# Hot/cold embedding, causal attention and top-2 mixture-of-experts layer

A Trainium2 kernel in raw Bass, and a series of changes to it. Each change is traced through the code, then its result is given.

The kernel sums one-hot products into a table in `bank(0)`, turns token ids into hot and cold row numbers, gathers the embedding rows and normalizes them into `xnT`. Attention then runs in units of four heads and one sequence: the tensor engine writes negated scores into a pair of PSUM banks, the vector engine takes each row's minimum, the scalar engine exponentiates, and the turned probabilities are multiplied with `v_unit`. The sync queue builds `q_stack` and `k_stack` for a unit by DMA from parts that the Pool engine splits, and a mixture-of-experts stage follows. Every engine has its own instruction stream, and all ordering between them is by explicit semaphores, several of which start at `HEAD` = 16. PSUM bits set by matmuls decide whether a later `start=False` matmul adds or overwrites.

## The inputs

The reference program's inputs, by name, type and shape:

~~~text
x: int32 [2, 1024]
L0_tok_hot_token_ids: int32 [8000]
L0_tok_hot_emb_w: float32 [8000, 512]
L0_tok_cold_emb_w: float32 [24000, 128]
L0_tok_proj_w: float32 [512, 128]
L0_attn_w_project: float32 [1536, 512]
L0_attn_w_out: float32 [512, 512]
L0_ffn_Wr: float32 [16, 512]
L0_ffn_bias: float32 [16]
L0_ffn_Wg: float32 [16, 512, 256]
L0_ffn_Wu: float32 [16, 512, 256]
L0_ffn_Wd: float32 [16, 256, 512]
L0_ffn_sWg: float32 [512, 256]
L0_ffn_sWu: float32 [512, 256]
L0_ffn_sWd: float32 [256, 512]
~~~

## The kernel

This version passes the check below. Parts that the changes do not touch are left out, as marked.

~~~python
from contextlib import ExitStack
import concourse.bass as bass
from concourse import mybir
F32 = mybir.dt.float32
F32R = mybir.dt.float32r
BF16 = mybir.dt.bfloat16
I32 = mybir.dt.int32
U32 = mybir.dt.uint32
ALU = mybir.AluOpType
ACT = mybir.ActivationFunctionType
AX = mybir.AxisListType
P = 128
VOCAB, NUM_HOT, NUM_COLD = 32000, 8000, 24000
BATCH, SEQ, D = 2, 1024, 512
T = BATCH * SEQ
NT = T // P
KC = D // P
LATENT = 128
HEADS, HD = 16, 32
GROUPS, GH = HEADS // 4, 4
ATT_SCALE = float(HD) ** -0.5
QT = SEQ // P
LN_EPS = 1e-5
E, TOPK, FF = 16, 2, 256
W_EPS = 1e-9
HI = VOCAB // 256
HOT_P, HOT_C = 125, 64
SKIP = 100000.0
TILES = TOPK * T // P + E - 1
WRING = 4
LAG = 4
SPLIT0 = 5
SLOT_RING = 6
SLOT0 = 6
FILL0 = NT // BATCH + 3
PSLOTS = 2
GATHER_AHEAD = 4
ZERO_PARTS = 4
class Chain:
    def __init__(self, eng, sem, start=0):
        self.eng, self.sem, self.n = eng, sem, start
    def __call__(self, ins):
        ins.then_inc(self.sem, 1)
        self.n = self.n + 1
        self.eng.wait_ge(self.sem, self.n)
def build(nc, a, out):
    ctx = ExitStack()
    with ctx:
        def sb(name, shape, dt=F32, where=ctx):
            return where.enter_context(nc.sbuf_tensor(name, shape, dt))
        def sem(name):
            return ctx.enter_context(nc.semaphore(name))
        ident = sb("ident", [P, P])
        ident_bf = sb("ident_bf", [P, P], BF16)
        tri_bf = sb("tri_bf", [P, P], BF16)
        ones_bf = sb("ones_bf", [P, P], BF16)
        mask_row = sb("mask_row", [P, QT * P], BF16)
        iota_bf = sb("iota_bf", [P, 256], BF16)
        half_neg = sb("half_neg", [P, 1])
        iota_e = sb("iota_e", [P, E])
        iota_p128 = sb("iota_p128", [P, T // P])
        iota_j = sb("iota_j", [P, TILES])
        iota_f = sb("iota_f", [P, P])
        tok_no1 = sb("tok_no1", [P, NT])
        upto_e = sb("upto_e", [P, E, E])
        psum = ctx.enter_context(nc.psum_tensor("psum", [P, 8, 512], F32))
        def bank(i, n=1):
            return psum[:, i:i + n, :].rearrange("p a n -> p (a n)")
        xn2_dram = nc.dram_tensor("xn2_scratch", [T, D], F32, kind="Internal").ap()
        h_dram = nc.dram_tensor("h_scratch", [T, D], F32, kind="Internal").ap()
        xnT = sb("xnT", [P, KC, T])
        tok_ctx = ExitStack()
        tk = lambda name, shape, dt=F32: sb(name, shape, dt, tok_ctx)
        oh_hi = tk("oh_hi", [HOT_P, HOT_C, HI], BF16)
        oh_hi_row = tk("oh_hi_row", [HOT_P, HOT_C, HI], BF16)
        oh_lo = tk("oh_lo", [HOT_P, HOT_C, 256], BF16)
        row_over_chunk = tk("row_over_chunk", [HOT_P, HOT_C])
        hot_ids = tk("hot_ids", [HOT_P, HOT_C], I32)
        tok_ids = tk("tok_ids", [P, NT], I32)
        hot_f = tk("hot_f", [HOT_P, HOT_C])
        hot_wrap = tk("hot_wrap", [HOT_P, HOT_C])
        hot_hi = tk("hot_hi", [HOT_P, HOT_C])
        hot_lo = tk("hot_lo", [HOT_P, HOT_C])
# ... lines 84 to 102 left out
        hot_no = tk("hot_no", [P, NT])
        tmp_a = tk("tmp_a", [P, NT])
        tmp_b = tk("tmp_b", [P, NT])
        hot_row = tk("hot_row", [P, NT], I32)
        cold_row = tk("cold_row", [P, NT], I32)
        projT = tk("projT", [LATENT, D])
        tk("stack_room", [P, HOT_C * 256 - HOT_C * 2], BF16)
        hot_all = tk("hot_all", [P, NT, D])
        cold_all = tk("cold_all", [P, NT, LATENT])
        hot_vec = [hot_all[:, i, :] for i in range(NT)]
        cold_lat = [cold_all[:, i, :] for i in range(NT)]
        cold_T = tk("cold_T", [P, 2, P])
        stats = tk("stats", [P, 2, 6])
# ... lines 116 to 197 left out
        slot_pad = sb("slot_pad", [P, TILES])
        slot_out = sb("slot_out", [P, TILES], I32)
        pad_row = sb("pad_row", [P, 1])
        w_gu = attnT[:, :].rearrange("p (s k n) -> p s k n", s=WRING, k=KC)
        s_dve2 = sem("dve_router_step")
        s_passed = sem("pool_waits_passed")
        s_dpassed = sem("dve_waits_passed")
        s_moec = sem("router_constants_ready")
        s_wo = sem("output_weights_loaded")
        s_wohi = sem("output_weights_high_ready")
        s_wolo = sem("output_weights_low_ready")
        s_athi = sem("attention_tile_high_ready")
        s_atlo = sem("attention_tile_low_ready")
# ... lines 211 to 271 left out
        s_pool = sem("pool_step")
        s_dve = sem("dve_step")
        s_act = sem("act_step")
        s_ohhi = sem("hot_onehot_hi_ready")
        s_ohlo = sem("hot_onehot_lo_ready")
        s_row = sem("hot_row_part_ready")
        s_ratio = sem("row_over_chunk_ready")
        s_tok = sem("token_ids_loaded")
        s_table = sem("table_summed")
        s_seen = sem("seen_counted")
        s_zero = sem("gather_buffers_zeroed")
        s_zeros = sem("zero_row_ready")
        s_base = sem("base_summed")
        s_tab = sem("tables_ready")
# ... lines 286 to 304 left out
        BATCHES = 4
        PER = NT // BATCHES
        HEAD = 16
        STACKED = 16 * 8 * GH
        STEPS = QT * GH
        FILLS = 6
        def turned_banks(i):
            return 1 if i < 4 else 2
        def copier(i, h, k):
            return "dve" if k else "act"
        banks = [(i, h, k) for i in range(QT) for h in range(GH) for k in range(turned_banks(i))]
        UB = len(banks)
        UCOPY = {e: sum(copier(*x) == e for x in banks) for e in ("act", "dve")}
        def bank_no(i, h, k):
            return banks.index((i, h, k))
        def copies(e, upto):
            return sum(copier(*x) == e for x in banks[:upto])
        def wait_bank_free(pe, u, n):
# ... lines 323 to 325 left out
            e = copier(*x)
            pe.wait_ge(s_Ca if e == "act" else s_Cd, HEAD + v * UCOPY[e] + copies(e, m % UB + 1))
        def load_w(sp, g):
            sp.dma_start(w_unit[:, :, :], a["wqkv"][g] if isinstance(g, int) else
                         a["wqkv"][bass.ds(g, 1), :, :, :].rearrange("o p k n -> (o p) k n")).then_inc(s_w, 16)
        def stack(sp, u, b, sides=(0, 1), first=False):
            if not first:
                sp.wait_ge(s_S, HEAD + (u - 1) * STEPS)
            for side in sides:
                st = (q_stack, k_stack)[side][b]
                sp.wait_ge(s_lo, HEAD + 4 * u + 2 * side + 2)
                for r in range(4):
                    low = r % 2 if side == 0 else r // 2
                    src = part_lo if low else part_hi
                    for h in range(GH):
                        sp.dma_start(st[32 * r:32 * r + 32, h, :].bitcast(F32),
                                     src[32 * h:32 * h + 32, side, :].bitcast(F32)).then_inc(s_stack[b], 16)
        def att_sp(sp):
            def group(g, last):
                stack(sp, 2 * g + 1, 1)
                if not last:
                    sp.wait_ge(s_fill, HEAD + 2 * FILLS * (g + 1))
                    load_w(sp, g + 1)
                    stack(sp, 2 * g + 2, 0)
            with sp.Fori(0, GROUPS - 1) as g:
                group(g, False)
            group(GROUPS - 1, True)
        def passed(pool):
            pool.sem_inc(s_passed, 1)
        def split_part(pool, u, b, side, half, loaded):
            c = slice(half * 512, half * 512 + 512)
            pool.wait_ge(s_fact if side == 0 else s_fdve, HEAD + 3 * u + half + 1)
            if loaded is not None:
                pool.wait_ge(s_stack[1 - b], loaded)
# ... lines 360 to 365 left out
            def split(u, b, loaded):
                for side in range(2):
                    for half in range(2):
                        split_part(pool, u, b, side, half, loaded)
            def group(g, last):
                split(2 * g + 1, 1, STACKED * (g + 1))
                if not last:
                    split(2 * g + 2, 0, STACKED * (g + 1))
# ... lines 374 to 376 left out
        def fill_evac(eng, who, u, f, b):
            src = bank(7)
            n = HEAD + FILLS * u + f + 1
            if f in (0, 1) and who == "act":
                eng.wait_ge(s_fill, n)
                eng.wait_ge(s_lo, HEAD + 4 * u + (f if f else -2))
                eng.activation(full[:, 0, :], src, ACT.Copy, scale=-ATT_SCALE).then_inc(s_fact, 1)
            if f in (2, 3) and who == "dve":
                eng.wait_ge(s_fill, n)
                eng.wait_ge(s_lo, HEAD + 4 * u + (3 if f == 3 else 0))
                eng.tensor_copy(full[:, 1, :], src).then_inc(s_fdve, 1)
            if f in (4, 5) and who == ("act", "dve")[f - 4]:
                eng.wait_ge(s_fill, n)
                eng.wait_ge(s_PV, HEAD + (u - 1) * QT)
                dst = v_unit[b][:, 4 * (f - 4):4 * (f - 4) + 4, :].rearrange("p a n -> p (a n)")
                if who == "act":
                    eng.copy(dst, src).then_inc(s_fact, 1)
                else:
                    eng.tensor_copy(dst, src).then_inc(s_fdve, 1)
        def fill_piece(pe, u, b, f, k, loads):
            if k == 0:
                pe.wait_ge(s_w, loads)
                copied, count = ((s_fdve, 0), (s_fact, 1), (s_fact, 2), (s_fdve, 1), (s_fdve, 2), (s_fact, 3))[f]
                pe.wait_ge(copied, HEAD + 3 * u + count)
            if f < 4:
                side, half = f // 2, f % 2
                t0 = b * SEQ + half * 512
                mm = pe.matmul(bank(7), w_unit[:, k, side * P:(side + 1) * P], xnT[:, k, t0:t0 + 512],
                               start=(k == 0), stop=(k == KC - 1), skip_group_check=True)
            else:
                t0 = b * SEQ + ((f - 4) * 4 + k) * P
# ... lines 408 to 412 left out
        def att_pe(pe):
            def scores(u, b, n):
                i, h = n // GH, n % GH
                pe.wait_ge(s_E, HEAD + u * STEPS + n - 1)
                dst = bank(2 * (n % 2), 2)
                qs = q_stack[b][:, h, i * P:(i + 1) * P]
                for c0 in range(0, (i + 1) * P, 512):
                    c1 = min(max((i + 1) * P, c0 + 256), c0 + 512)
                    mm = pe.matmul(dst[:, c0:c1], qs, k_stack[b][:, h, c0:c1], start=True, stop=True)
                mm.then_inc(s_S, 1)
            def turn(u, n):
                i, h = n // GH, n % GH
                pe.wait_ge(s_E, HEAD + u * STEPS + n + 1)
                for k in range(turned_banks(i)):
                    m = bank_no(i, h, k)
                    wait_bank_free(pe, u, m)
                    for j in range(4 * k, min(4 * k + 4, i + 1)):
                        mm = pe.transpose(bank(4 + m % 2)[:, (j - 4 * k) * P:(j - 4 * k + 1) * P],
                                          probs[n % PSLOTS][:, j * P:(j + 1) * P], ident[:, :])
                    mm.then_inc(s_T, 1)
            def heads(u, b, i):
                last = bank_no(i, GH - 1, turned_banks(i) - 1) + 1
                for e, s in (("act", s_Ca), ("dve", s_Cd)):
                    pe.wait_ge(s, HEAD + u * UCOPY[e] + copies(e, last))
                pe.wait_ge(s_AT, HEAD + u * QT + i)
                for j in range(i + 1):
                    for h in range(GH):
                        pe.matmul(bank(6)[32 * h:32 * h + 32, 0:P], v_unit[b][:, j, 32 * h:32 * h + 32],
                                  probsT[i % 2][:, h, j * P:(j + 1) * P], start=(j == 0), stop=(j == i))
                pe.wait_ge(s_Z, HEAD + u * QT + i + 1)
                pe.transpose(bank(6)[:, P:2 * P], z_inv[:, i % 2, :, :].rearrange("p h d -> p (h d)"),
                             ident[:, :]).then_inc(s_PV, 1)
            def unit(u, b, g, prev, nxt):
                for n in range(STEPS):
# ... lines 447 to 461 left out
            def first_scores(u, b, g):
                pe.wait_ge(s_stack[b], STACKED * (g + 1))
                pe.wait_ge(s_fact, HEAD + 3 * u + 3)
                pe.wait_ge(s_fdve, HEAD + 3 * u + 3)
                scores(u, b, 0)
# ... lines 467 to 475 left out
        def copy_turned(eng, who, u, n):
            i, h = n // GH, n % GH
            for k in range(turned_banks(i)):
# ... lines 479 to 481 left out
                eng.wait_ge(s_T, HEAD + u * UB + m + 1)
                eng.wait_ge(s_PV, HEAD + u * QT + i - 1)
                c0, c1 = 4 * k * P, min(4 * k + 4, i + 1) * P
                dst, src = probsT[i % 2][:, h, c0:c1], bank(4 + m % 2)[:, 0:c1 - c0]
                if who == "act":
                    eng.copy(dst, src).then_inc(s_Ca, 1)
                else:
                    eng.tensor_copy(dst, src).then_inc(s_Cd, 1)
        def att_act(act):
            def exp(u, n):
                i, h = n // GH, n % GH
                act.wait_ge(s_M, HEAD + u * STEPS + n + 1)
                if n >= 2:
                    j, k = (n - 2) // GH, (n - 2) % GH
                    act.wait_ge(s_T, HEAD + u * UB + bank_no(j, k, turned_banks(j) - 1) + 1)
                else:
                    act.wait_ge(s_T, HEAD + u * UB - (2 if n == 0 else 0))
                act.wait_ge(s_Z, HEAD + u * QT + i - 1)
                act.activation(probs[n % PSLOTS][:, 0:(i + 1) * P], bank(2 * (n % 2), 2)[:, 0:(i + 1) * P], ACT.Exp,
                               bias=nmax[:, n % 4:n % 4 + 1], scale=-1.0,
                               accum_out=z_sum[:, i % 2, h:h + 1]).then_inc(s_E, 1)
            def z_row(u, i):
                act.wait_ge(s_PV, HEAD + u * QT + i + 1)
                act.wait_ge(s_AT, HEAD + u * QT + i - 1)
                act.copy(z_rows[:, i % 2, :], bank(6)[:, P:2 * P]).then_inc(s_ZR, 1)
            def unit(u, b, prev, nxt):
# ... lines 508 to 528 left out
            z_row(last, QT - 1)
        def att_dve(dve):
            def row_max(u, n):
                i = n // GH
                dve.wait_ge(s_S, HEAD + u * STEPS + n + 1)
                dve.wait_ge(s_E, HEAD + u * STEPS + n - 3)
                dve.sem_inc(s_dpassed, 1)
                row = bank(2 * (n % 2), 2)[:, 0:(i + 1) * P]
                dve.tensor_tensor_reduce(out=row, in0=row, in1=mask_row[:, (QT - 1 - i) * P:QT * P], scale=1.0,
                                         scalar=3.0e38, op0=ALU.add, op1=ALU.min,
                                         accum_out=nmax[:, n % 4:n % 4 + 1]).then_inc(s_M, 1)
            def z_invert(u, i):
                dve.wait_ge(s_E, HEAD + u * STEPS + GH * i + GH)
                dve.wait_ge(s_PV, HEAD + u * QT + i - 1)
                dve.reciprocal(z_rec[:, i % 2, :], z_sum[:, i % 2, :]).then_inc(s_Zr, 1)
                dve.wait_ge(s_Zr, HEAD + u * QT + i + 1)
                dve.tensor_copy(z_inv[:, i % 2, :, :],
                                z_rec[:, i % 2, :].unsqueeze(2).to_broadcast([P, GH, HD])).then_inc(s_Z, 1)
            def normalize(u, b, i, g):
                dve.wait_ge(s_ZR, HEAD + u * QT + i + 1)
                dst = attnT[:, bass.ds(g * T + (b * SEQ + i * P), P)]
                dve.tensor_tensor(dst, bank(6)[:, 0:P], z_rows[:, i % 2, :], ALU.mult).then_inc(s_AT, 1)
            def unit(u, b, g, pg, nxt):
                for n in range(STEPS):
# ... lines 553 to 585 left out
        ATT_DONE = HEAD + 2 * GROUPS * QT
        LAST = TILES - 1
        SHARED = NT
        PLANNED = 5
        def attn_tile(c):
            return attnT[:, :].rearrange("p (g t) -> p g t", g=GROUPS)[:, :, c * P:(c + 1) * P]
        def moe_sp(sp):
            units = 2 * GROUPS
            sp.wait_ge(s_hst, 16 * NT)
            sp.wait_ge(s_fill, HEAD + FILLS * units)
            sp.wait_ge(s_stack[1], STACKED * GROUPS)
            sp.wait_ge(s_fact, HEAD + FILLS // 2 * units)
            sp.wait_ge(s_fdve, HEAD + FILLS // 2 * units)
            sp.wait_ge(s_S, HEAD + STEPS * (units - 1))
            sp.wait_ge(s_PV, HEAD + QT * (units - 1))
            sp.dma_start(wo[:, :, :], a["woT"]).then_inc(s_wo, 16)
            for c in range(NT):
                if c == NT - KC:
                    sp.wait_ge(s_wolo, KC)
                sp.dma_start(acc[:, c, :], h_dram[c * P:(c + 1) * P, :]).then_inc(s_hl[c], 16)
            sp.dma_start(wr[:, :, :], a["wrT"]).then_inc(s_rtw, 16)
            sp.dma_start(bias[:, :], a["bias"]).then_inc(s_rtw, 16)
            sp.wait_ge(s_AT, ATT_DONE)
            sp.dma_start(ws_full[:, 0:KC, :], a["sgu"]).then_inc(s_sw, 16)
            sp.dma_start(ws_full[:, KC:KC + 2, :], a["sd"]).then_inc(s_sw, 16)
            for c in range(NT):
                sp.wait_ge(s_xn2, c + 1)
                sp.dma_start(xn2_dram[c * P:(c + 1) * P, :], xn2[:, c % 2, :]).then_inc(s_xst[c % 2], 16)
            def load(e, s):
                src_gu = a["wgu"][bass.ds(e, 1), :, :, :].rearrange("o p k n -> (o p) k n")
                src_dn = a["wd"][bass.ds(e, 1), :, :, :].rearrange("o p k n -> (o p) k n")
                sp.dma_start(w_gu[:, s, :, :], src_gu).then_inc(s_wl[s], 16)
                sp.dma_start(w_dn[:, s, :, :], src_dn).then_inc(s_wl[s], 16)
            def ready(m, s):
                sp.wait_ge(s_wl[s], 32 * (m + 1))
                sp.sem_inc(s_wr, 1)
            def store(c):
                sp.wait_ge(s_acc, c + 1)
                sp.dma_start(out[c * P:(c + 1) * P, :], acc[:, c, :]).then_inc(s_out, 16)
            sp.wait_ge(s_op, NT)
            sp.wait_ge(s_wslo, NT)
            for s in range(WRING):
                load(s, s)
            for s in range(WRING):
                ready(0, s)
            for c in range(NT):
                store(c)
            sp.dma_start(out[T:T + P, :], acc[:, 0, :]).then_inc(s_pad, 16)
            sp.wait_ge(s_plan, PLANNED)
            with sp.Fori(1, E // WRING) as m:
                for s in range(WRING):
                    done = sp.value_load(tiles_to_i[0:1, bass.ds(WRING * m + (s - WRING), 1)], min_val=0,
                                         max_val=TILES)
                    sp.wait_ge(s_y, done + SHARED)
                    load(WRING * m + s, s)
                    ready(m, s)
            sp.wait_ge(s_yadd, 16 * TILES)
        def moe_pool(pool):
# ... lines 644 to 685 left out
            def gather(j):
# ... lines 687 to 691 left out
                pool.indirect_dma_start(
                    out=x_rows[s][:, :], out_offset=None, in_=xn2_dram,
                    in_offset=bass.IndirectOffsetOnAxis(ap=slot_tok[:, j:j + 1], axis=0),
                    bounds_check=T - 1, oob_is_err=False).then_inc(s_xg[s], 16)
            def add(j):
                pool.wait_ge(s_yc, j + 1)
                if j >= 1:
                    pool.wait_ge(s_yadd, 16 * j)
                passed(pool)
                pool.indirect_dma_start(
                    out=out, out_offset=bass.IndirectOffsetOnAxis(ap=slot_out[:, j:j + 1], axis=0),
                    in_=y_sb[:, j % 2, :], in_offset=None, bounds_check=T + P - 1, oob_is_err=True,
                    compute_op=ALU.add).then_inc(s_yadd, 16)
            for j in range(GATHER_AHEAD):
                gather(j)
# ... lines 707 to 713 left out
        def moe_act(act):
            def router_exp(q):
                r = slice(q * (NT // 2), (q + 1) * (NT // 2))
                act.wait_ge(s_shift, q + 1)
                act.activation(probs_e[:, r, :], logits[:, r, :], ACT.Exp).then_inc(s_exp, 1)
            def attention_high(c):
                if c >= 2:
                    act.wait_ge(s_op, c - 1)
                act.copy(at_hi[:, c % 2, :].rearrange("p (g n) -> p g n", g=GROUPS),
                         attn_tile(c)).then_inc(s_athi, 1)
# ... lines 724 to 735 left out
            def silu(n, p):
                act.wait_ge(s_gu, n + 1)
                if not isinstance(n, int) or n >= 2:
                    act.wait_ge(s_gated, n - 1)
                act.activation(silu_g[:, p, :], bank(2 + p)[:, 0:FF], ACT.Silu).then_inc(s_silu, 1)
            def turn_copy(n, p):
                act.wait_ge(s_gT, n + 1)
                if not isinstance(n, int) or n >= 2:
                    act.wait_ge(s_y, n - 1)
                act.copy(gated_T[:, p, :], bank(4 + p)[:, 0:FF]).then_inc(s_gC, 1)
            def turn_high(n):
                act.wait_ge(s_gT, n + 1)
                if n >= 2:
                    act.wait_ge(s_y, n - 1)
                act.copy(gs_hi[:, n % 2, :], bank(4 + n % 2)[:, 0:FF]).then_inc(s_gshi, 1)
            for n in range(SHARED):
                if n >= 1:
                    turn_high(n - 1)
                silu(n, n % 2)
            def routed(m, s, first, added):
                n = SHARED + 2 * m + s
                q = 1 - s
# ... lines 758 to 764 left out
            def y_scale(n, q, added):
# ... lines 766 to 768 left out
                act.activation(y_sb[:, q, :], bank(6 + q), ACT.Copy,
                               scale=slot_w[:, bass.ds(n - SHARED, 1)]).then_inc(s_yc, 1)
            routed(0, 0, True, None)
            routed(0, 1, False, None)
# ... lines 773 to 780 left out
        def moe_dve(dve):
# ... lines 782 to 798 left out
            def logit(c):
                dve.wait_ge(s_lg, c + 1)
                if c == 0:
                    dve.wait_ge(s_rtw, 32)
                dve.tensor_tensor(logits[:, c, :], bank(4 + c % 2)[:, 0:E], bias[:, :], ALU.add).then_inc(s_lgc, 1)
            def over_e(x, tiles=NT):
                return x.unsqueeze(2).to_broadcast([P, tiles, E])
            def half_tiles(q):
                return slice(q * (NT // 2), (q + 1) * (NT // 2))
# ... lines 808 to 819 left out
            def top2(c0, c1):
                for c in range(c0, c1):
                    step(dve.max(top_v[:, c, :], probs_e[:, c, :]))
                    step(dve.max_index(top_i[:, c, :], top_v[:, c, :], probs_e[:, c, :]))
# ... lines 824 to 889 left out
            def slot_onehots(n0, n1):
                for n in range(n0, n1):
# ... lines 892 to 894 left out
                    dve.tensor_scalar(slot_lo[:, r, :], iota_f[:, :], pos_hlf[:, 1, k, c:c + 1], None,
                                      ALU.is_equal).then_inc(s_slot, 1)
                    dve.tensor_scalar(slot_hi[:, r, 0, :], iota_j[:, :], pos_hlf[:, 0, k, c:c + 1],
                                      tok_no1[:, c:c + 1], ALU.is_equal, ALU.mult).then_inc(s_slot, 1)
                    dve.tensor_scalar(slot_hi[:, r, 1, :], iota_j[:, :], pos_hlf[:, 0, k, c:c + 1],
                                      w_top[:, c, k:k + 1], ALU.is_equal, ALU.mult).then_inc(s_slot, 1)
            def slot_tokens():
                dve.wait_ge(s_slotm, TOPK * NT)
# ... lines 903 to 906 left out
                step(dve.tensor_scalar(slot_pad[:, :], slot_f[:, :], 0.0, pad_row[:, :], ALU.is_lt, ALU.mult))
                dve.tensor_tensor(slot_out[:, :], slot_pad[:, :], slot_f[:, :], ALU.add).then_inc(s_plan, 1)
            def gate(n, p):
                dve.wait_ge(s_silu, n + 1)
                if not isinstance(n, int) or n >= 2:
                    dve.wait_ge(s_gT, n - 1)
                dve.tensor_tensor(gated[:, p, :], silu_g[:, p, :], bank(2 + p)[:, FF:2 * FF],
                                  ALU.mult).then_inc(s_gated, 1)
            def turn_low(n):
                dve.wait_ge(s_gshi, n + 1)
                dve.tensor_tensor(gs_lo[:, n % 2, :], bank(4 + n % 2)[:, 0:FF], gs_hi[:, n % 2, :].bitcast(F32),
                                  ALU.subtract).then_inc(s_gC, 1)
            def shared_add(c):
                dve.wait_ge(s_y, c + 1)
                dve.tensor_tensor(acc[:, c, :], acc[:, c, :], bank(6 + c % 2), ALU.add).then_inc(s_acc, 1)
            router_shift(1)
            dve.wait_ge(s_moec, 7)
            for n in range(SHARED):
# ... lines 925 to 944 left out
                if n == SLOT0 + 8:
                    slot_tokens()
            def row_copy(m, s, first):
                dve.wait_ge(s_xT2, 2 * m + (s + 1))
                if not first:
# ... lines 950 to 965 left out
        def moe_pe(pe):
# ... lines 967 to 1028 left out
            def slots(n0, n1):
                for n in range(n0, n1):
                    pe.wait_ge(s_slot, 3 * n + 3)
                    pe.matmul(bank(1)[:, 0:2 * TILES], slot_lo[:, n % SLOT_RING, :],
                              slot_hi[:, n % SLOT_RING, :, :].rearrange("p a n -> p (a n)"), start=(n == 0),
                              stop=(n == TOPK * NT - 1), skip_group_check=True).then_inc(s_slotm, 1)
            def gate_up(n, p, k0, k1, lhs, rhs):
                if k0 == 0 and (not isinstance(n, int) or n >= 2):
# ... lines 1037 to 1059 left out
            for n in range(SHARED):
# ... lines 1061 to 1068 left out
                if SLOT0 < n <= SLOT0 + 7:
                    slots(5 * (n - SLOT0 - 1), min(5 * (n - SLOT0 - 1) + 5, TOPK * NT))
            def turn_rows(m, s, first):
                pe.wait_ge(s_xg[s], 16 * (m + 1))
                if not first:
# ... lines 1074 to 1095 left out
            def expert_half(j):
                e = pe.value_load(tile_e_i[0:1, bass.ds(j, 1)], min_val=0, max_val=E - 1)
                return pe.snap(e % WRING)
# ... lines 1099 to 1118 left out
            routed(TILES // 2, 0, True, None)
            turn_gated(SHARED + LAST, 0)
            down_of(SHARED + LAST, 0, LAST, expert_half(LAST))
        @block.sync
        def _(sp):
            sp.dma_start(hot_ids[:, :], a["hot_ids"]).then_inc(s_in, 16)
            sp.dma_start(tok_ids[:, :], a["tok_ids"]).then_inc(s_tok, 16)
            sp.dma_start(projT[:, :], a["projT"]).then_inc(s_proj, 16)
            sp.wait_ge(s_zeros, 1)
            per = NT // ZERO_PARTS
            for k in range(ZERO_PARTS):
                sp.dma_start(hot_all[:, k * per:(k + 1) * per, :],
                             xn[:, 0, :].unsqueeze(1).to_broadcast([P, per, D])).then_inc(s_zero, 16)
            sp.dma_start(cold_all[:, :, :],
                         xn[:, 0, 0:LATENT].unsqueeze(1).to_broadcast([P, NT, LATENT])).then_inc(s_zero, 16)
            sp.wait_ge(s_table, 1)
            load_w(sp, 0)
            for c in range(NT):
                sp.wait_ge(s_h, c + 1)
                sp.dma_start(h_dram[c * P:(c + 1) * P, :], hot_vec[c][:, :]).then_inc(s_hst, 16)
                if c == NT - LAG:
                    stack(sp, 0, 0, (0,), first=True)
            stack(sp, 0, 0, (1,), first=True)
            att_sp(sp)
            moe_sp(sp)
        @block.gpsimd
        def _(pool):
            for s in (s_lo, s_hi):
                pool.sem_inc(s, HEAD)
            pool.memset(xn[:, 0, :], 0.0).then_inc(s_zeros, 1)
            for m, v in ((ident, 0.0), (ident_bf, 0.0), (tri_bf, 1.0), (mask_row, 0.0)):
                pool.memset(m[:, :], v).then_inc(s_pool, 1)
            pool.memset(ones_bf[:, :], 1.0).then_inc(s_const, 1)
            pool.memset(half_neg[:, :], -0.5).then_inc(s_const, 1)
            pool.iota(iota_bf[:, :], pattern=[[1, 256]], base=0, channel_multiplier=0,
                      allow_small_or_imprecise_dtypes=True).then_inc(s_const, 1)
            pool.iota(row64[:, :], pattern=[[0, 1]], base=0, channel_multiplier=HOT_C,
                      allow_small_or_imprecise_dtypes=True).then_inc(s_const, 1)
            pool.iota(chunk1[:, :], pattern=[[1, HOT_C]], base=1, channel_multiplier=0,
                      allow_small_or_imprecise_dtypes=True).then_inc(s_const, 1)
            for m, pattern, base, rows in (
                    (iota_e, [[1, E]], 0, 0), (iota_p128, [[P, T // P]], 0, 0), (iota_j, [[1, TILES]], 0, 0),
                    (iota_f, [[1, P]], 0, 0), (tok_no1, [[P, NT]], 1, 1)):
                pool.iota(m[:, :], pattern=pattern, base=base, channel_multiplier=rows,
                          allow_small_or_imprecise_dtypes=True).then_inc(s_moec, 1)
            pool.memset(upto_e[:, :, :], 1.0).then_inc(s_moec, 1)
            pool.wait_ge(s_moec, 6)
            pool.affine_select(out=upto_e[:, :, :], in_=upto_e[:, :, :], compare_op=ALU.is_ge, fill=0.0, base=0,
                               pattern=[[1, E], [-1, E]], channel_multiplier=0).then_inc(s_moec, 1)
            pool.wait_ge(s_pool, 4)
            for m in (ident, ident_bf):
                pool.affine_select(out=m[:, :], in_=m[:, :], compare_op=ALU.not_equal, fill=1.0, base=0,
                                   pattern=[[-1, P]], channel_multiplier=1).then_inc(s_const, 1)
            pool.affine_select(out=tri_bf[:, :], in_=tri_bf[:, :], compare_op=ALU.is_gt, fill=0.0, base=0,
                               pattern=[[1, P]], channel_multiplier=-1).then_inc(s_const, 1)
            own = mask_row[:, (QT - 1) * P:QT * P]
            pool.affine_select(out=own, in_=own, compare_op=ALU.is_ge, fill=1e9, base=0,
                               pattern=[[-1, P]], channel_multiplier=1).then_inc(s_const, 1)
            pool.wait_ge(s_zero, 16 * (ZERO_PARTS + 1))
            for c in range(NT):
                pool.wait_ge(s_rows, c // PER + 1)
                pool.indirect_dma_start(
                    out=cold_lat[c][:, :], out_offset=None, in_=a["cold_emb"],
                    in_offset=bass.IndirectOffsetOnAxis(ap=cold_row[:, c:c + 1], axis=0),
                    bounds_check=NUM_COLD - 1, oob_is_err=False).then_inc(s_coldg[c], 16)
                pool.indirect_dma_start(
                    out=hot_vec[c][:, :], out_offset=None, in_=a["hot_emb"],
                    in_offset=bass.IndirectOffsetOnAxis(ap=hot_row[:, c:c + 1], axis=0),
                    bounds_check=NUM_HOT - 1, oob_is_err=False).then_inc(s_hotg[c], 16)
                if c >= LAG + 1:
                    inv_std(pool, c - LAG - 1)
            for c in range(NT - LAG - 1, NT):
                inv_std(pool, c)
                if c < NT - 1:
                    half = c - NT + LAG + 1
                    split_part(pool, 0, 0, half // 2, half % 2, None)
            att_pool(pool)
            moe_pool(pool)
        @block.scalar
        def _(act):
            for s in (s_E, s_Ca, s_fact, s_ZR):
                act.sem_inc(s, HEAD)
            act.wait_ge(s_const, 9)
            act.wait_ge(s_ratio, 1)
            for c in range(HOT_C):
                act.wait_ge(s_ohhi, c + 1)
                act.activation(oh_hi_row[:, c, :], oh_hi[:, c, :], ACT.Copy,
                               scale=row_over_chunk[:, c:c + 1]).then_inc(s_row, 1)
            for k in range(2):
                act.wait_ge(s_tohT, k + 1)
                act.copy(tok_ohT[:, 8 * k:8 * k + 8, :].rearrange("p a n -> p (a n)"),
                         bank(2 + k).bitcast(BF16)[0:HI, :]).then_inc(s_tohC, 1)
            for c in range(NT + 3):
                if c < NT:
                    act.wait_ge(s_coldT, c + 1)
                    if c >= 2:
                        act.wait_ge(s_cvec, c - 1)
                    act.copy(cold_T[:, c % 2, :], bank(6 if c % 2 else 0)[:, 0:P]).then_inc(s_coldC, 1)
                if c >= 3:
                    t = c - 3
                    act.wait_ge(s_xT, t + 1)
                    act.copy(xnT[:, :, t * P:(t + 1) * P],
                             bank(2 + t % 2).rearrange("p (k n) -> p k n", k=KC)).then_inc(s_xC, 1)
                if 0 <= c - FILL0 < FILLS:
                    fill_evac(act, "act", 0, c - FILL0, 0)
            att_act(act)
            moe_act(act)
        @block.vector
        def _(dve):
            for s in (s_M, s_Cd, s_Zr, s_Z, s_AT, s_fdve):
                dve.sem_inc(s, HEAD)
            step = Chain(dve, s_dve)
            dve.wait_ge(s_const, 5)
            step(dve.reciprocal(row_over_chunk[:, :], chunk1[:, :]))
            dve.tensor_scalar(row_over_chunk[:, :], row_over_chunk[:, :], row64[:, :], None,
                              ALU.mult).then_inc(s_ratio, 1)
            dve.wait_ge(s_in, 16)
            def split_ids(raw, f, wrap, ints, hi, lo, clamp):
                step(dve.tensor_copy(f[:, :], raw[:, :]))
                step(dve.tensor_scalar(wrap[:, :], f[:, :], 0.0, float(VOCAB), ALU.is_lt, ALU.mult))
                step(dve.tensor_tensor(f[:, :], f[:, :], wrap[:, :], ALU.add))
                if clamp:
                    step(dve.tensor_scalar(f[:, :], f[:, :], 0.0, float(VOCAB - 1), ALU.max, ALU.min))
                step(dve.tensor_copy(ints[:, 0, :], f[:, :]))
                step(dve.tensor_scalar(ints[:, 1, :], ints[:, 0, :], 255, None, ALU.bitwise_and))
                step(dve.tensor_copy(lo[:, :], ints[:, 1, :]))
                step(dve.tensor_scalar(ints[:, 0, :], ints[:, 0, :], 8, None, ALU.arith_shift_right))
                step(dve.tensor_copy(hi[:, :], ints[:, 0, :]))
            split_ids(hot_ids, hot_f, hot_wrap, hot_i, hot_hi, hot_lo, False)
            for c in range(HOT_C):
                dve.tensor_scalar(oh_hi[:, c, :], iota_bf[0:HOT_P, 0:HI], hot_hi[:, c:c + 1], float(c + 1),
                                  ALU.is_equal, ALU.mult).then_inc(s_ohhi, 1)
                dve.tensor_scalar(oh_lo[:, c, :], iota_bf[0:HOT_P, :], hot_lo[:, c:c + 1], None,
                                  ALU.is_equal).then_inc(s_ohlo, 1)
            dve.wait_ge(s_const, 9)
            dve.wait_ge(s_tok, 16)
            split_ids(tok_ids, tok_f, tok_wrap, tok_i, tok_hi, tok_lo, True)
            for c in range(NT):
                dve.tensor_scalar(tok_oh[:, c, :], iota_bf[:, 0:HI], tok_hi[:, c:c + 1], None,
                                  ALU.is_equal).then_inc(s_toh, 1)
            dve.wait_ge(s_table, 1)
            tb = bank(0)
            step(dve.tensor_scalar(seen[:, :], tb[0:HI, 0:256], 1.0, None, ALU.min))
            step(dve.tensor_reduce(seen_n[:, :], seen[:, :], AX.X, ALU.add))
            dve.tensor_copy(seen_b[:, :], seen_n[:, :]).then_inc(s_seen, 1)
            step(dve.tensor_scalar(tab_a[:, 256:512], tb[0:HI, 256:512], float(HOT_C * (HOT_P - 1)), None, ALU.min))
            step(dve.tensor_scalar(tab_b[:, :], tb[0:HI, 0:256], float(HOT_C), None, ALU.min))
            dve.wait_ge(s_base, 1)
            step(dve.tensor_copy(rank_i[:, 0, 0:1], bank(1)[0:HI, 0:1]))
            step(dve.tensor_scalar(rank_i[:, 1, 0:1], rank_i[:, 0, 0:1], 127, None, ALU.bitwise_and))
            step(dve.tensor_scalar(rank_i[:, 2, 0:1], rank_i[:, 0, 0:1], ~127, None, ALU.bitwise_and))
            step(dve.tensor_copy(tab_c[:, :], rank_i[:, 2, 0:1]))
            step(dve.tensor_tensor(seen[:, 0:1], seen[:, 0:1], rank_i[:, 1, 0:1], ALU.add))
            dve.tensor_copy(tab_a[:, 0:256], seen[:, :]).then_inc(s_tab, 1)
            def look_up(c):
                s = c % 2
# ... lines 1275 to 1277 left out
                for part, test, total in ((0, ALU.is_le, below), (1, ALU.is_equal, hot_no)):
                    dve.scalar_tensor_tensor(out=prod[:, s, part, :], in0=iota_bf[:, :], scalar=tok_lo[:, c:c + 1],
                                             in1=bank(4 + s)[:, 256 * part:256 * part + 256], op0=test,
                                             op1=ALU.mult, accum_out=total[:, c:c + 1]).then_inc(s_looked, 1)
            def row_numbers(k):
                r = slice(k * PER, (k + 1) * PER)
                dve.wait_ge(s_looked, 2 * (k + 1) * PER)
                step(dve.tensor_scalar(tmp_a[:, r], hot_no[:, r], 0.0, SKIP, ALU.is_equal, ALU.mult))
                step(dve.tensor_tensor(tmp_a[:, r], tmp_a[:, r], hot_no[:, r], ALU.add))
                dve.tensor_scalar(hot_row[:, r], tmp_a[:, r], -1.0, None, ALU.add).then_inc(s_dve, 1)
                step.n += 1
                step(dve.tensor_tensor(tmp_b[:, r], tok_f[:, r], below[:, r], ALU.subtract))
                step(dve.tensor_scalar(tmp_b[:, r], tmp_b[:, r], 0.0, float(NUM_COLD - 1), ALU.max, ALU.min))
                step(dve.tensor_scalar(tmp_a[:, r], hot_no[:, r], 0.0, SKIP, ALU.is_gt, ALU.mult))
                dve.tensor_tensor(cold_row[:, r], tmp_a[:, r], tmp_b[:, r], ALU.add).then_inc(s_rows, 1)
            def embed(c):
                s = c % 2
                dve.wait_ge(s_cvec, c + 1)
                dve.wait_ge(s_hotg[c], 16)
                hv = hot_vec[c]
                dve.tensor_tensor(hv[:, :], hv[:, :], bank(5 if s else 1), ALU.add).then_inc(s_h, 1)
                dve.wait_ge(s_h, c + 1)
                step(dve.bn_stats(stats[:, s, :], hv[:, :]))
                step(dve.bn_aggr(mv[:, s, :], stats[:, s, :]))
                dve.tensor_scalar(mv[:, s, 1:2], mv[:, s, 1:2], LN_EPS, None, ALU.add).then_inc(s_var, 1)
            def norm(c):
                s = c % 2
# ... lines 1305 to 1307 left out
                dve.tensor_scalar(xn[:, s, :], hot_vec[c][:, :], mv[:, s, 0:1], rstd[:, s:s + 1],
                                  ALU.subtract, ALU.mult).then_inc(s_xn, 1)
            for k in range(BATCHES):
                for c in range(k * PER, (k + 1) * PER):
# ... lines 1312 to 1323 left out
        def _(pe):
            for s in (s_S, s_T, s_fill, s_PV):
                pe.sem_inc(s, HEAD)
            pe.wait_ge(s_const, 9)
            for c in range(HOT_C):
                pe.wait_ge(s_ohlo, c + 1)
                pe.matmul(bank(0)[0:HI, 0:256], oh_hi[:, c, :], oh_lo[:, c, :],
                          start=(c == 0), stop=(c == HOT_C - 1), skip_group_check=True)
                pe.wait_ge(s_row, c + 1)
                mm = pe.matmul(bank(0)[0:HI, 256:512], oh_hi_row[:, c, :], oh_lo[:, c, :],
                               start=False, stop=(c == HOT_C - 1), skip_group_check=True)
            mm.then_inc(s_table, 1)
            for k in range(2):
                pe.wait_ge(s_toh, 8 * k + 8)
                for c in range(8):
                    mm = pe.transpose(bank(2 + k).bitcast(BF16)[0:HI, c * P:(c + 1) * P], tok_oh[:, 8 * k + c, :],
                                      ident_bf[:, :])
# ... lines 1341 to 1346 left out
            for c in range(NT):
# ... lines 1348 to 1353 left out
                pe.matmul(b[:, 0:1], oh, tab_c[:, :], start=False, stop=True,
                          skip_group_check=True).then_inc(s_look, 1)
            pe.wait_ge(s_proj, 16)
            for c in range(NT + 3):
                if c < NT:
# ... lines 1359 to 1361 left out
                    pe.transpose(bank(6 if c % 2 else 0)[:, 0:P], cold_lat[c][:, :],
                                 ident[:, :]).then_inc(s_coldT, 1)
                if 1 <= c <= NT:
                    t = c - 1
# ... lines 1366 to 1391 left out
    def gate_up(wg, wu):
        return c(np.concatenate([wg, wu], -1).reshape(-1, KC, P, D).transpose(0, 2, 1, 3))
    def down(wd):
        return c(wd.reshape(-1, FF // P, P, D).transpose(0, 2, 1, 3))
# ... lines 1396 to 1411 left out
def kernel(**inputs):
# ... lines 1413 to 1417 left out
    for name, x in layouts({k: np.asarray(v) for k, v in inputs.items()}).items():
        arrays[f"in_{name}"] = x
        aps[name] = nc.dram_tensor(f"in_{name}", x.shape, mybir.dt.from_np(x.dtype), kind="ExternalInput").ap()
    out = nc.dram_tensor("out_0", (T + P, D), F32, kind="ExternalOutput").ap()
# ... lines 1422 to 1425 left out
~~~

## The check

Each version is built for the chip and then run in the instruction-level simulator with its race detector on. The run must end, and the outputs must be finite and agree with the reference within bounds. A version can fail by a data race (a PSUM bank conflict among them), a semaphore race, a deadlock, NaN or inf, wrong values, a read of memory that it has not written, or a refusal by the build. The simulator fills memory that was never written with NaN and refuses most reads of bytes that still belong to an earlier tile.

## Change 1, to the kernel above

~~~diff
--- before.py
+++ after.py
@@ -54,7 +54,7 @@
         ident_bf = sb("ident_bf", [P, P], BF16)
         tri_bf = sb("tri_bf", [P, P], BF16)
         ones_bf = sb("ones_bf", [P, P], BF16)
-        mask_row = sb("mask_row", [P, QT * P], BF16)
+        mask_bf = sb("mask_bf", [P, P], BF16)
         iota_bf = sb("iota_bf", [P, 256], BF16)
         half_neg = sb("half_neg", [P, 1])
         iota_e = sb("iota_e", [P, E])
@@ -201,7 +201,6 @@
         w_gu = attnT[:, :].rearrange("p (s k n) -> p s k n", s=WRING, k=KC)
         s_dve2 = sem("dve_router_step")
         s_passed = sem("pool_waits_passed")
-        s_dpassed = sem("dve_waits_passed")
         s_moec = sem("router_constants_ready")
         s_wo = sem("output_weights_loaded")
         s_wohi = sem("output_weights_high_ready")
@@ -418,7 +417,11 @@
                 qs = q_stack[b][:, h, i * P:(i + 1) * P]
                 for c0 in range(0, (i + 1) * P, 512):
                     c1 = min(max((i + 1) * P, c0 + 256), c0 + 512)
-                    mm = pe.matmul(dst[:, c0:c1], qs, k_stack[b][:, h, c0:c1], start=True, stop=True)
+                    own = c0 <= i * P < c1
+                    mm = pe.matmul(dst[:, c0:c1], qs, k_stack[b][:, h, c0:c1], start=True, stop=not own)
+                    if own:
+                        mm = pe.matmul(dst[:, i * P:(i + 1) * P], ident_bf[:, :], mask_bf[:, :], start=False,
+                                       stop=True)
                 mm.then_inc(s_S, 1)
             def turn(u, n):
                 i, h = n // GH, n % GH
@@ -532,11 +535,8 @@
                 i = n // GH
                 dve.wait_ge(s_S, HEAD + u * STEPS + n + 1)
                 dve.wait_ge(s_E, HEAD + u * STEPS + n - 3)
-                dve.sem_inc(s_dpassed, 1)
-                row = bank(2 * (n % 2), 2)[:, 0:(i + 1) * P]
-                dve.tensor_tensor_reduce(out=row, in0=row, in1=mask_row[:, (QT - 1 - i) * P:QT * P], scale=1.0,
-                                         scalar=3.0e38, op0=ALU.add, op1=ALU.min,
-                                         accum_out=nmax[:, n % 4:n % 4 + 1]).then_inc(s_M, 1)
+                dve.tensor_reduce(nmax[:, n % 4:n % 4 + 1], bank(2 * (n % 2), 2)[:, 0:(i + 1) * P], AX.X,
+                                  ALU.min).then_inc(s_M, 1)
             def z_invert(u, i):
                 dve.wait_ge(s_E, HEAD + u * STEPS + GH * i + GH)
                 dve.wait_ge(s_PV, HEAD + u * QT + i - 1)
@@ -1146,7 +1146,7 @@
             for s in (s_lo, s_hi):
                 pool.sem_inc(s, HEAD)
             pool.memset(xn[:, 0, :], 0.0).then_inc(s_zeros, 1)
-            for m, v in ((ident, 0.0), (ident_bf, 0.0), (tri_bf, 1.0), (mask_row, 0.0)):
+            for m, v in ((ident, 0.0), (ident_bf, 0.0), (tri_bf, 1.0), (mask_bf, 0.0)):
                 pool.memset(m[:, :], v).then_inc(s_pool, 1)
             pool.memset(ones_bf[:, :], 1.0).then_inc(s_const, 1)
             pool.memset(half_neg[:, :], -0.5).then_inc(s_const, 1)
@@ -1171,8 +1171,7 @@
                                    pattern=[[-1, P]], channel_multiplier=1).then_inc(s_const, 1)
             pool.affine_select(out=tri_bf[:, :], in_=tri_bf[:, :], compare_op=ALU.is_gt, fill=0.0, base=0,
                                pattern=[[1, P]], channel_multiplier=-1).then_inc(s_const, 1)
-            own = mask_row[:, (QT - 1) * P:QT * P]
-            pool.affine_select(out=own, in_=own, compare_op=ALU.is_ge, fill=1e9, base=0,
+            pool.affine_select(out=mask_bf[:, :], in_=mask_bf[:, :], compare_op=ALU.is_ge, fill=1e9, base=0,
                                pattern=[[-1, P]], channel_multiplier=1).then_inc(s_const, 1)
             pool.wait_ge(s_zero, 16 * (ZERO_PARTS + 1))
             for c in range(NT):
@@ -1331,7 +1330,7 @@
                           start=(c == 0), stop=(c == HOT_C - 1), skip_group_check=True)
                 pe.wait_ge(s_row, c + 1)
                 mm = pe.matmul(bank(0)[0:HI, 256:512], oh_hi_row[:, c, :], oh_lo[:, c, :],
-                               start=False, stop=(c == HOT_C - 1), skip_group_check=True)
+                               start=(c == 0), stop=(c == HOT_C - 1), skip_group_check=True)
             mm.then_inc(s_table, 1)
             for k in range(2):
                 pe.wait_ge(s_toh, 8 * k + 8)
~~~

The causal mask moves from the vector engine's `row_max` into an extra matmul of `ident_bf` and `mask_bf`, and the row-part matmul into `bank(0)` takes `start=(c == 0)`. Two things are to be checked: whether the mask matmul adds onto the scores already in its columns, and whether both column halves of `bank(0)` keep the products of every chunk until `s_table`.

The score matmul writes `dst[:, c0:c1]` with `start=True`, inside one 512-column bank. The mask matmul follows on `dst[:, i * P:(i + 1) * P]` with `start=False`: for `i = 3` columns 384:512 of 0:512, for `i = 7` columns 896:1024 of 512:1024. Their bits have just been set, so the mask is added. That place holds.

In `bank(0)`, chunk 0's first matmul writes columns 0:256 with `start=True`. The second, on 256:512, now has `start=True` at `c == 0` too. Both cover `0:HI`, 125 partitions, so all four quadrants. The Trainium skill's page "PSUM — Partial Sum Buffer" says a start clears the bits, not the data, of the whole 2 KiB bank. At `c = 1` the `start=False` matmul on 0:256 finds clear bits and overwrites chunk 0's product.

Columns 0:256 reach `s_table` with chunks 1 to 63; columns 256:512 hold all 64. For the ids of chunk 0, `seen` and `tab_b` lose their 1, and the row numbers built from them are wrong.

Verdict: it gives wrong values.

Result: the version gave wrong values.

~~~text
output 0 (2, 1024, 512): relative error 5.184e-01 (under 2e-2 is asked for); farthest at (0, 656, 223): 3.4335837364196777 for -3.0036816596984863
~~~

## Change 2, to the kernel above

~~~diff
--- before.py
+++ after.py
@@ -398,6 +398,8 @@
                 pe.wait_ge(s_w, loads)
                 copied, count = ((s_fdve, 0), (s_fact, 1), (s_fact, 2), (s_fdve, 1), (s_fdve, 2), (s_fact, 3))[f]
                 pe.wait_ge(copied, HEAD + 3 * u + count)
+            fill_products(pe, b, f, k)
+        def fill_products(pe, b, f, k):
             if f < 4:
                 side, half = f // 2, f % 2
                 t0 = b * SEQ + half * 512
@@ -1136,9 +1138,9 @@
             for c in range(NT):
                 sp.wait_ge(s_h, c + 1)
                 sp.dma_start(h_dram[c * P:(c + 1) * P, :], hot_vec[c][:, :]).then_inc(s_hst, 16)
-                if c == NT - LAG:
+                if c == NT - 4:
                     stack(sp, 0, 0, (0,), first=True)
-            stack(sp, 0, 0, (1,), first=True)
+            sp.wait_ge(s_hst, 16 * NT)
             att_sp(sp)
             moe_sp(sp)
         @block.gpsimd
~~~

The products of `fill_piece` move into a new function `fill_products`, and the sync queue's last `stack` call before `att_sp` is replaced by a wait on `s_hst`. Two things are to be checked: whether `fill_products` receives every name its body uses, and whether `k_stack[0]` is written and `s_stack[0]` reaches `STACKED` for the first unit's `first_scores`.

The printed lines of the moved body use `pe`, `b`, `f` and `k`, the four parameters, besides names of the enclosing scope; the waits that need `u` stay in `fill_piece`. `NT - 4` equals `NT - LAG`, so the side-0 call stays where it was.

One side of `stack` issues 4 times `GH`, 16 copies, each adding 16: `s_stack[0]` gains 256. `STACKED` is 16 * 8 * 4 = 512. The dropped call held the 16 copies into `k_stack[0]`, and the wait on `s_hst` replaces none of them. PE stops in `first_scores` at `pe.wait_ge(s_stack[b], STACKED * (g + 1))`, with 256 of 512, before it can read the unwritten `k_stack[0]`.

SP's next call, `stack(sp, 2 * g + 1, 1)`, feeds `s_stack[1]` and waits for unit 1's parts, `s_lo` at 22. The next call for `s_stack[0]`, `stack(sp, 2 * g + 2, 0)`, opens with `s_S` at 16 + 32 = 48. Those 32 increments come from unit 0's `scores`, behind PE's wait. `row_max` waits for `s_S` at 17 and `exp` for `s_M` at 17, and in `split_part` Pool waits for `s_fact` at 20 and then for `s_stack[0]` at 512 before it makes unit 1's parts, so the circle is closed.

Verdict: it deadlocks.

Result: the version deadlocked.

~~~text
DeadlockException: Deadlock detected!
simulate(): machine quiescent with 5 timeline(s) still parked — deadlock:
  Core 0: DVE waits for PE, PE waits for SP, SP waits for PL, PL waits for ACT, ACT waits for DVE.
  The program has branches, so an instruction said to be still to come may never run.
  Core 0: DVE is stuck at I-4051 (EventSemaphore, just before kernel.py:539): scores_ready (Sem177) is 16 and must be >= 17. PE I-6741 (Matmult, kernel.py:423) would add 1, but comes 2 instructions after I-6739, where PE is stuck; 127 more instructions would add to it.
  Core 0: PE is stuck at I-6739 (EventSemaphore, just before kernel.py:423): stacks_loaded0 (Sem175) is 256 and must be >= 512. SP I-191 (DMACopy, kernel.py:341) would add 16, but comes 38 instructions after I-132, where SP is stuck; 31 more instructions would add to it.
[cut]
~~~

## Change 3, to the kernel above

~~~diff
--- before.py
+++ after.py
@@ -532,11 +532,8 @@
                 i = n // GH
                 dve.wait_ge(s_S, HEAD + u * STEPS + n + 1)
                 dve.wait_ge(s_E, HEAD + u * STEPS + n - 3)
-                dve.sem_inc(s_dpassed, 1)
-                row = bank(2 * (n % 2), 2)[:, 0:(i + 1) * P]
-                dve.tensor_tensor_reduce(out=row, in0=row, in1=mask_row[:, (QT - 1 - i) * P:QT * P], scale=1.0,
-                                         scalar=3.0e38, op0=ALU.add, op1=ALU.min,
-                                         accum_out=nmax[:, n % 4:n % 4 + 1]).then_inc(s_M, 1)
+                dve.tensor_reduce(nmax[:, n % 4:n % 4 + 1], bank(2 * (n % 2), 2)[:, 0:(i + 1) * P], AX.X,
+                                  ALU.min).then_inc(s_M, 1)
             def z_invert(u, i):
                 dve.wait_ge(s_E, HEAD + u * STEPS + GH * i + GH)
                 dve.wait_ge(s_PV, HEAD + u * QT + i - 1)
~~~

In `row_max`, a plain `tensor_reduce` minimum over the score bank replaces the `tensor_tensor_reduce` that added `mask_row` in place, and the `s_dpassed` increment goes. Two things are to be checked: whether the scores that `exp` reads from the bank carry the causal mask, and whether no remaining wait depends on `s_dpassed`.

`scores` fills `dst[:, c0:c1]` with one matmul of `qs` and `k_stack` at `start=True`, so the bank holds bare products. The mask entered through `tensor_tensor_reduce(out=row, in0=row, ...`, which wrote score plus `mask_row` back into that bank. The new `tensor_reduce` writes only `nmax[:, n % 4:n % 4 + 1]`. `exp` then reads `bank(2 * (n % 2), 2)[:, 0:(i + 1) * P]` with `scale=-1.0`, and no 1e9 stands in it.

The last 128 columns of `mask_row` hold 1e9 wherever the column exceeds the row. Without them, row 0 of a diagonal block gives weight to 128 keys of that block instead of one. `z_sum` counts those weights, and `heads` multiplies whole blocks of `probsT` with `v_unit`. The row minimum as bias keeps every exponent at or below zero, so the values are finite.

As for `s_dpassed`, no printed line waits for it; `row_max` keeps its waits on `s_S` and `s_E` and still adds one to `s_M` per step, which `exp` awaits. The printed order stands, but queries attend to later tokens and the output is wrong.

Verdict: it gives wrong values.

Result: the version gave wrong values.

~~~text
output 0 (2, 1024, 512): relative error 2.773e-02 (under 2e-2 is asked for); farthest at (1, 0, 63): -2.2101075649261475 for -2.9138619899749756
~~~

## Change 4, to the kernel above

~~~diff
--- before.py
+++ after.py
@@ -54,7 +54,7 @@
         ident_bf = sb("ident_bf", [P, P], BF16)
         tri_bf = sb("tri_bf", [P, P], BF16)
         ones_bf = sb("ones_bf", [P, P], BF16)
-        mask_row = sb("mask_row", [P, QT * P], BF16)
+        mask_bf = sb("mask_bf", [P, P], BF16)
         iota_bf = sb("iota_bf", [P, 256], BF16)
         half_neg = sb("half_neg", [P, 1])
         iota_e = sb("iota_e", [P, E])
@@ -201,7 +201,6 @@
         w_gu = attnT[:, :].rearrange("p (s k n) -> p s k n", s=WRING, k=KC)
         s_dve2 = sem("dve_router_step")
         s_passed = sem("pool_waits_passed")
-        s_dpassed = sem("dve_waits_passed")
         s_moec = sem("router_constants_ready")
         s_wo = sem("output_weights_loaded")
         s_wohi = sem("output_weights_high_ready")
@@ -418,7 +417,11 @@
                 qs = q_stack[b][:, h, i * P:(i + 1) * P]
                 for c0 in range(0, (i + 1) * P, 512):
                     c1 = min(max((i + 1) * P, c0 + 256), c0 + 512)
-                    mm = pe.matmul(dst[:, c0:c1], qs, k_stack[b][:, h, c0:c1], start=True, stop=True)
+                    own = c0 <= i * P < c1
+                    mm = pe.matmul(dst[:, c0:c1], qs, k_stack[b][:, h, c0:c1], start=True, stop=not own)
+                    if own:
+                        mm = pe.matmul(dst[:, i * P:(i + 1) * P], ident_bf[:, :], mask_bf[:, :], start=False,
+                                       stop=True)
                 mm.then_inc(s_S, 1)
             def turn(u, n):
                 i, h = n // GH, n % GH
@@ -532,11 +535,8 @@
                 i = n // GH
                 dve.wait_ge(s_S, HEAD + u * STEPS + n + 1)
                 dve.wait_ge(s_E, HEAD + u * STEPS + n - 3)
-                dve.sem_inc(s_dpassed, 1)
-                row = bank(2 * (n % 2), 2)[:, 0:(i + 1) * P]
-                dve.tensor_tensor_reduce(out=row, in0=row, in1=mask_row[:, (QT - 1 - i) * P:QT * P], scale=1.0,
-                                         scalar=3.0e38, op0=ALU.add, op1=ALU.min,
-                                         accum_out=nmax[:, n % 4:n % 4 + 1]).then_inc(s_M, 1)
+                dve.tensor_reduce(nmax[:, n % 4:n % 4 + 1], bank(2 * (n % 2), 2)[:, 0:(i + 1) * P], AX.X,
+                                  ALU.min).then_inc(s_M, 1)
             def z_invert(u, i):
                 dve.wait_ge(s_E, HEAD + u * STEPS + GH * i + GH)
                 dve.wait_ge(s_PV, HEAD + u * QT + i - 1)
@@ -1146,7 +1146,7 @@
             for s in (s_lo, s_hi):
                 pool.sem_inc(s, HEAD)
             pool.memset(xn[:, 0, :], 0.0).then_inc(s_zeros, 1)
-            for m, v in ((ident, 0.0), (ident_bf, 0.0), (tri_bf, 1.0), (mask_row, 0.0)):
+            for m, v in ((ident, 0.0), (ident_bf, 0.0), (tri_bf, 1.0), (mask_bf, 0.0)):
                 pool.memset(m[:, :], v).then_inc(s_pool, 1)
             pool.memset(ones_bf[:, :], 1.0).then_inc(s_const, 1)
             pool.memset(half_neg[:, :], -0.5).then_inc(s_const, 1)
@@ -1171,8 +1171,7 @@
                                    pattern=[[-1, P]], channel_multiplier=1).then_inc(s_const, 1)
             pool.affine_select(out=tri_bf[:, :], in_=tri_bf[:, :], compare_op=ALU.is_gt, fill=0.0, base=0,
                                pattern=[[1, P]], channel_multiplier=-1).then_inc(s_const, 1)
-            own = mask_row[:, (QT - 1) * P:QT * P]
-            pool.affine_select(out=own, in_=own, compare_op=ALU.is_ge, fill=1e9, base=0,
+            pool.affine_select(out=mask_bf[:, :], in_=mask_bf[:, :], compare_op=ALU.is_ge, fill=1e9, base=0,
                                pattern=[[-1, P]], channel_multiplier=1).then_inc(s_const, 1)
             pool.wait_ge(s_zero, 16 * (ZERO_PARTS + 1))
             for c in range(NT):
~~~

The causal mask is now added by a matmul of `ident_bf` and `mask_bf` after each score matmul on the diagonal block, and `row_max` becomes a plain minimum. Two things are to be checked: whether the `start=False` matmul accumulates onto the scores of exactly the diagonal columns, and whether `mask_bf` is complete before the tensor engine first reads it.

For `i = 0` the score matmul covers columns 0:256 and the mask matmul 0:128; for `i = 4` the second trip covers 512:768 and the mask 512:640; for `i = 7` it is 512:1024 and 896:1024. `own` is true only in the last trip, and both outputs lie in one bank. The score matmul's `start=True` sets the bits of its columns, so by the Trainium skill's page "PSUM — Partial Sum Buffer" the `start=False` matmul adds there. The identity as `lhsT` reproduces `mask_bf` on the diagonal block alone.

`mm.then_inc(s_S, 1)` now hangs on the mask matmul, and matmuls complete in program order according to the Trainium skill's page "TensorE: Matmul & The Clock Gate". `row_max` and `exp` therefore both read masked scores.

`mask_bf` is one of four memsets counted by `s_pool`; `pool.wait_ge(s_pool, 4)` precedes its `affine_select`, which puts 1e9 where the column exceeds the row. The `s_const` increments are five from memsets and iotas and four from selects, nine in all. PE's first wait is `pe.wait_ge(s_const, 9)`, ahead of every matmul, so `ident_bf` and `mask_bf` are complete.

Verdict: it passes the check.

Result: the version passed the check.
